# A change to a kernel

A Trainium2 kernel in Tile for eight cores. Each change is traced through the code before it is run; then its result is given, and at the end why.

## The inputs

From the reference program:

~~~python
kernel_name = 'mk_recurrent_d1_jaxref_r2_ae2d22'
~~~

The reference program's inputs, by name, type and shape, before any split over the cores:

~~~text
L0_attn_x: bfloat16 [4, 1024, 1024]
L0_attn_wq: bfloat16 [1024, 1024]
L0_attn_wk: bfloat16 [256, 1024]
L0_attn_wv: bfloat16 [256, 1024]
L0_attn_wo: bfloat16 [1024, 1024]
L0_ffn_in_gamma: bfloat16 [1024]
L0_ffn_in_beta: bfloat16 [1024]
L0_ffn_agg_w: bfloat16 [1024, 1024]
L0_ffn_agg_b: bfloat16 [1024]
L0_ffn_pn_gamma: bfloat16 [1024]
L0_ffn_pn_beta: bfloat16 [1024]
L0_ffn_d1_w: bfloat16 [1024, 4096]
L0_ffn_d1_b: bfloat16 [4096]
L0_ffn_d2_w: bfloat16 [4096, 1024]
L0_ffn_d2_b: bfloat16 [1024]
L0_ffn_bc_w: bfloat16 [1024, 1024]
L0_ffn_bc_b: bfloat16 [1024]
L0_ffn_gate_w: bfloat16 [1024, 1024]
L0_ffn_gate_b: bfloat16 [1024]
L0_ffn_out_gamma: bfloat16 [1024]
L0_ffn_out_beta: bfloat16 [1024]
~~~

## The kernel

This version passes the check below.

~~~python
import ml_dtypes
import numpy as np
import concourse.bass as bass
from concourse import mybir
from concourse import dve_ops
from concourse.libnrt import ArmIdentity
from concourse.kernels.custom_comms.operand import get_peer_info
from concourse.masks import make_identity
BF = mybir.dt.bfloat16
F32 = mybir.dt.float32
OP = mybir.AluOpType
AF = mybir.ActivationFunctionType
AX = mybir.AxisListType
ENG = mybir.EngineType
GROUPS = [list(range(8))]
ISQ = float(1.0 / np.sqrt(32.0))
ARM_PA = {a.logical: a.pa for a in (ArmIdentity(k, n=128) for k in range(128))}
ALL8 = ("core_a", "core_b", "hbm")
def input_shard_spec():
    return {
        "L0_attn_x": (("core_a", "core_b"), None, None),
        "L0_attn_wq": ("hbm", None),
        "L0_attn_wk": ("hbm", None),
        "L0_attn_wv": ("hbm", None),
        "L0_attn_wo": ("hbm", None),
        "L0_ffn_agg_w": (None, "hbm"),
        "L0_ffn_agg_b": ("hbm",),
        "L0_ffn_d1_w": (None, ALL8),
        "L0_ffn_d1_b": (ALL8,),
        "L0_ffn_d2_w": (ALL8, None),
        "L0_ffn_bc_w": (None, "hbm"),
        "L0_ffn_bc_b": ("hbm",),
        "L0_ffn_gate_w": (None, "hbm"),
        "L0_ffn_gate_b": ("hbm",),
        "L0_ffn_out_gamma": ("hbm",),
        "L0_ffn_out_beta": ("hbm",),
    }
def _tables():
    hd = 32
    theta = 1.0 / 10000.0 ** (np.arange(0, hd, 2, dtype=np.float32) / hd)
    fr = np.arange(1024, dtype=np.float32)[:, None] * theta[None, :]
    cos, sin = np.cos(fr), np.sin(fr)
    cT = np.repeat(cos.T, 2, axis=0)
    sT = np.repeat(sin.T, 2, axis=0)
    cT = np.tile(cT, (4, 1)).astype(np.float32)
    sT = np.tile(sT, (4, 1)).astype(np.float32)
    R = np.zeros((128, 128), np.float32)
    for i in range(64):
        R[2 * i + 1, 2 * i] = -1.0
        R[2 * i, 2 * i + 1] = 1.0
    W = np.zeros((128, 2, 2, 128), np.float32)
    for s in range(2):
        for q in range(128):
            k = s * 64 + q % 64 + 1
            W[q, s, 0, :] = np.where(np.arange(128) < k, -32768.0, 0.0)
            W[q, s, 1, :] = np.where(np.arange(128) >= k, 1.0, 0.0)
    W = W.reshape(128, 512)
    oh = np.zeros((8, 128, 4), np.float32)
    for r in range(8):
        oh[r, :, r // 2] = 1.0
    return cT, sT, R, W, oh
def kernel(tc, ins, outs):
    nc = tc.nc
    out = outs[0]
    V, A, G, PE, SP = nc.vector, nc.scalar, nc.gpsimd, nc.tensor, nc.sync
    cT, sT, R, W, oh = _tables()
    t_cos = nc.inline_tensor(cT, name="t_cos")
    t_sin = nc.inline_tensor(sT, name="t_sin")
    t_R = nc.inline_tensor(R.astype(ml_dtypes.bfloat16), name="t_R")
    t_W = nc.inline_tensor(W.astype(ml_dtypes.bfloat16), name="t_W")
    pad = np.zeros((2, 32, 1024), ml_dtypes.bfloat16)
    pad[0, 0, :] = 1.0
    t_pad = nc.inline_tensor(pad, name="t_pad")
    t_oh = nc.inline_tensor(oh, name="t_oh")
    recv = [nc.dram_tensor(f"recv_out{c}", [4, 256, 1024], BF) for c in range(4)]
    x = ins["L0_attn_x"][0]
    with (
        tc.sbuf_pool(name="const", bufs=1) as cp,
        tc.sbuf_pool(name="work", bufs=2) as wp,
        tc.psum_pool(name="psb", bufs=3) as pb,
        tc.psum_pool(name="psa", bufs=1) as pa,
        tc.psum_pool(name="psf", bufs=1) as pf,
        tc.manual_schedule(),
    ):
        TORD = [7, 6, 5, 4, 3, 2, 1, 0]
        xr = cp.tile([128, 8, 1024], BF, name="xr", tag="big")
        wkraw = cp.tile([128, 1024], BF, name="wkraw")
        A.dma_start(out=wkraw[:], in_=ins["L0_attn_wk"][:, :])
        for t in TORD:
            SP.dma_start(out=xr[:, t, :], in_=x[t * 128:(t + 1) * 128, :])
        wqraw = cp.tile([128, 4, 1024], BF, name="wqraw", tag="braw")
        for m in range(4):
            SP.dma_start(out=wqraw[:, m, :], in_=ins["L0_attn_wq"][m * 128:(m + 1) * 128, :])
        wvraw = cp.tile([128, 1024], BF, name="wvraw")
        A.dma_start(out=wvraw[:], in_=ins["L0_attn_wv"][:, :])
        Rb = cp.tile([128, 128], BF, name="Rb")
        A.dma_start(out=Rb[:], in_=t_R[:, :])
        pid = nc.sync.partition_id()
        hoff = (pid % 2) * 512
        ooff = 512 - (pid % 2) * 512
        ones_row = cp.tile([1, 128], BF, name="ones_row")
        V.memset(ones_row[:], 1.0)
        mhalf = cp.tile([128, 8], F32, name="mhalf")
        V.memset(mhalf[:], -0.5)
        ident = cp.tile([128, 128], BF, name="ident")
        make_identity(nc, ident[:])
        ones_f = cp.tile([128, 128], F32, name="ones_f")
        V.memset(ones_f[:], 1.0 / 1024.0)
        def colvec(nm, n):
            tl = cp.tile([128, n], BF, name="cv_" + nm)
            SP.dma_start(out=tl[:], in_=ins["L0_ffn_" + nm].rearrange("(k p) -> p k", p=128))
            return tl
        def load_w(nm, k):
            a = ins["L0_ffn_" + nm]
            tl = cp.tile([128, k, a.shape[1]], BF, name="w_" + nm, tag="w_" + nm.replace("bc", "agg"))
            SP.dma_start(out=tl[:], in_=a.rearrange("(k p) n -> p k n", p=128))
            return tl
        ing, inb = colvec("in_gamma", 8), colvec("in_beta", 8)
        aggw = load_w("agg_w", 8)
        aggb = colvec("agg_b", 4)
        cosT = cp.tile([128, 1024], F32, name="cosT")
        SP.dma_start(out=cosT[:], in_=t_cos[:, :])
        sinT = cp.tile([128, 1024], F32, name="sinT")
        SP.dma_start(out=sinT[:], in_=t_sin[:, :])
        ohs = cp.tile([128, 4], F32, name="ohs")
        SP.dma_start(out=ohs[:], in_=t_oh[bass.ds(pid, 1), :, :].rearrange("o p b -> p (o b)"))
        png, pnb = colvec("pn_gamma", 8), colvec("pn_beta", 8)
        d1b, d2b = colvec("d1_b", 4), colvec("d2_b", 8)
        d1w = load_w("d1_w", 8)
        kaug = cp.tile([128, 4, 1024], BF, name="kaug")
        qaug = cp.tile([128, 8, 1024], BF, name="qaug")
        for r in range(2):
            SP.dma_start(out=kaug[64 * r + 32:64 * r + 64, :, :],
                         in_=t_pad[0, :, :].rearrange("p (x q) -> p x q", x=1).to_broadcast([32, 4, 1024]))
            SP.dma_start(out=qaug[64 * r + 32:64 * r + 64, :, :],
                         in_=t_pad[1, :, :].rearrange("p (x q) -> p x q", x=1).to_broadcast([32, 8, 1024]))
        Wb = cp.tile([128, 512], BF, name="Wb")
        SP.dma_start(out=Wb[:], in_=t_W[:, :])
        UL = Wb[:].rearrange("p (s w i) -> p s w i", s=2, w=2)
        d2w = load_w("d2_w", 4)
        late = {}
        gw = late["gw"] = load_w("gate_w", 8)
        rows = late["rows"] = cp.tile([1, 2, 512], BF, name="rows")
        SP.dma_start(out=rows[:, 0, :], in_=ins["L0_ffn_gate_b"].rearrange("(o n) -> o n", o=1))
        SP.dma_start(out=rows[:, 1, :], in_=ins["L0_ffn_bc_b"].rearrange("(o n) -> o n", o=1))
        def tpose(blocks, pool=None, tag="b"):
            pt = (pool or pb).tile([128, len(blocks) * 128], BF, name="pt", tag=tag)
            for i, b in enumerate(blocks):
                PE.transpose(pt[:, i * 128:(i + 1) * 128], b, ident[:])
            return pt
        wkT = cp.tile([128, 8, 128], BF, name="wkT")
        wvT = cp.tile([128, 8, 128], BF, name="wvT")
        wqT = cp.tile([128, 8, 512], BF, name="wqT", tag="bT")
        xnT = cp.tile([128, 8, 1024], BF, name="xnT")
        mv = cp.tile([128, 8, 2], F32, name="mv")
        rstd = cp.tile([128, 8], F32, name="rstd")
        def wq_tp(m):
            pt = tpose([wqraw[:, m, k * 128:(k + 1) * 128] for k in range(8)])
            A.copy(out=wqT[:, :, m * 128:(m + 1) * 128], in_=pt[:].rearrange("p (k o) -> p k o", k=8))
        wsrc = cp.tile([128, 512], BF, name="wsrc")
        G.memset(wsrc[:], 0.0)
        def warm(n):
            ps = pf.tile([128, 512], F32, name="warm", tag="f")
            for i in range(n):
                PE.matmul(ps[:], lhsT=wsrc[:, 0:128], rhs=wsrc[:], start=True, stop=True)
        def stats(t):
            st = wp.tile([128, 2, 6], F32, name="st", bufs=3)
            for i in range(2):
                V.bn_stats(out=st[:, i, :], in_=xr[:, t, i * 512:(i + 1) * 512])
            V.bn_aggr(out=mv[:, t, :], in_=st[:])
            ve = wp.tile([128, 1], F32, name="ve", bufs=3)
            V.tensor_scalar(out=ve[:], in0=mv[:, t, 1:2], scalar1=1e-5, scalar2=None, op0=OP.add)
            G.tensor_tensor(out=rstd[:, t:t + 1], in0=ve[:], in1=mhalf[:, 0:1], op=OP.pow)
        def norm(t):
            xn = wp.tile([128, 1024], BF, name="xn")
            V.tensor_scalar(out=xn[:], in0=xr[:, t, :], scalar1=mv[:, t, 0:1], scalar2=rstd[:, t:t + 1],
                            op0=OP.subtract, op1=OP.mult)
            pt = tpose([xn[:, k * 128:(k + 1) * 128] for k in range(8)])
            A.copy(out=xnT[:, :, t * 128:(t + 1) * 128], in_=pt[:].rearrange("p (k q) -> p k q", k=8))
        def rsqrt(dst, src, n, eps):
            ve2 = wp.tile([128, n], F32, name="ve2")
            V.tensor_scalar(out=ve2[:], in0=src, scalar1=eps, scalar2=None, op0=OP.add)
            G.tensor_tensor(out=dst, in0=ve2[:], in1=mhalf[:, 0:n], op=OP.pow)
        def ln_cols(src2, nb, gam, bet, dst):
            V.tensor_tensor(out=src2[:, 1], in0=src2[:, 0], in1=src2[:, 0], op=OP.mult)
            yield
            ps = lnreg[:, 0:16 * nb]
            PE.matmul(ps, lhsT=ones_f[:], rhs=src2[:].rearrange("p s k b -> p (s k b)"), start=False, stop=True,
                      skip_group_check=True)
            yield
            mm = wp.tile([128, 2, nb], F32, name="mm")
            V.tensor_reduce(out=mm[:], in_=ps.rearrange("p (s k b) -> p s b k", s=2, k=8), axis=AX.X, op=OP.add)
            V.memset(ps, 0.0)
            va = wp.tile([128, nb], F32, name="va")
            V.tensor_tensor(out=va[:], in0=mm[:, 0, :], in1=mm[:, 0, :], op=OP.mult)
            V.tensor_tensor(out=va[:], in0=mm[:, 1, :], in1=va[:], op=OP.subtract)
            rs = wp.tile([128, nb], F32, name="rs")
            rsqrt(rs[:], va[:], nb, 1e-6)
            tt = wp.tile([128, 8, nb], F32, name="lntt")
            V.tensor_tensor(out=tt[:], in0=src2[:, 0], in1=mm[:, 0:1, :].to_broadcast([128, 8, nb]), op=OP.subtract)
            yield
            V.tensor_tensor(out=tt[:], in0=tt[:], in1=rs[:].rearrange("p (o b) -> p o b", o=1).to_broadcast([128, 8, nb]), op=OP.mult)
            V.tensor_tensor(out=tt[:], in0=tt[:], in1=gam[:].rearrange("p (k o) -> p k o", o=1).to_broadcast([128, 8, nb]), op=OP.mult)
            V.tensor_tensor(out=dst, in0=tt[:], in1=bet[:].rearrange("p (k o) -> p k o", o=1).to_broadcast([128, 8, nb]), op=OP.add)
            yield
        def gather_all(dst, src, expected=5000):
            with tc.collective(replica_groups=GROUPS, shared_outs=[dst], sems=1) as cc:
                inc = cc.remote_dma_broadcast_einops(dst, src, remote_sem=cc.sems[0], repeat="R p f -> S p R f")
                cc.wait_inc(cc.sems[0], inc, acquire=[dst], expected_ns=expected)
        fq = []
        cur = [None]
        def fstep():
            if cur[0] is None:
                if not fq:
                    return False
                cur[0] = fq.pop(0)
            if next(cur[0], "end") == "end":
                cur[0] = None
            return True
        def fdrain():
            while fstep():
                pass
        def urgent(g):
            fq.insert(0, g)
        accb = pa.tile([128, 512], F32, name="accb", tag="acc")
        V.memset(accb[:, 396:512], 0.0)
        lnreg, dreg, ereg = accb[:, 396:460], accb[:, 460:476], accb[:, 476:508]
        def ffn():
            xl = cp.tile([128, 2, 8, 1], F32, name="xl")
            V.tensor_copy(out=xl[:, 0], in_=xnT[:, :, 1023:1024])
            xln = cp.tile([128, 8, 1], BF, name="xln")
            yield from ln_cols(xl, 1, ing, inb, xln[:])
            ps = dreg[:, 0:4]
            for m in range(4):
                for k in range(8):
                    PE.matmul(ps[:, m:m + 1], lhsT=aggw[:, k, m * 128:(m + 1) * 128], rhs=xln[:, k, :],
                              start=False, stop=(k == 7), skip_group_check=True)
            yield
            th0 = cp.tile([128, 4], F32, name="th0")
            V.tensor_tensor(out=th0[:], in0=ps, in1=aggb[:], op=OP.add)
            V.memset(ps, 0.0)
            thall = cp.tile([128, 8, 4], F32, name="thall")
            gather_all(thall[:], th0[:])
            for _ in range(GAP):
                yield
            T2 = cp.tile([128, 2, 8, 4], F32, name="T2")
            thv = thall[:].rearrange("p (b h) m -> p h m b", h=2)
            for h in range(2):
                V.tensor_copy(out=T2[:, 0, 4 * h:4 * h + 4, :], in_=thv[:, h])
            for step in range(4):
                tb = wp.tile([128, 8, 4], BF, name="tb")
                yield from ln_cols(T2, 4, png, pnb, tb[:])
                ps = dreg.rearrange("p (a b) -> p a b", b=4)
                for m in range(4):
                    for k in range(8):
                        PE.matmul(ps[:, m, :], lhsT=d1w[:, k, m * 128:(m + 1) * 128], rhs=tb[:, k, :],
                                  start=False, stop=(k == 7), skip_group_check=True)
                yield
                hb = wp.tile([128, 4, 4], F32, name="hb")
                V.tensor_tensor(out=hb[:], in0=ps, in1=d1b[:].rearrange("p (k o) -> p k o", o=1).to_broadcast([128, 4, 4]), op=OP.add)
                V.memset(ps, 0.0)
                hg = wp.tile([128, 4, 4], BF, name="hg")
                A.activation(out=hg[:], in_=hb[:], func=AF.Gelu)
                yield
                yield
                ps = ereg.rearrange("p (a b) -> p a b", b=4)
                for mo in range(8):
                    for k in range(4):
                        PE.matmul(ps[:, mo, :], lhsT=d2w[:, k, mo * 128:(mo + 1) * 128], rhs=hg[:, k, :],
                                  start=False, stop=(k == 3), skip_group_check=True)
                yield
                part = cp.tile([128, 32], F32, name=f"part{step}")
                V.tensor_copy(out=part[:], in_=ps.rearrange("p k b -> p (k b)"))
                V.memset(ps, 0.0)
                allp = cp.tile([128, 8, 32], F32, name=f"allp{step}")
                gather_all(allp[:], part[:])
                for _ in range(GAP):
                    yield
                red = wp.tile([128, 8, 4], F32, name="red")
                V.tensor_reduce(out=red[:].rearrange("p k b -> p (k b)"), in_=allp[:].rearrange("p r f -> p f r"), axis=AX.X, op=OP.add)
                V.tensor_tensor(out=red[:], in0=red[:], in1=d2b[:].rearrange("p (k o) -> p k o", o=1).to_broadcast([128, 8, 4]), op=OP.add)
                V.tensor_tensor(out=T2[:, 0], in0=T2[:, 0], in1=red[:], op=OP.add)
            sel = wp.tile([128, 8, 4], F32, name="sel")
            V.tensor_tensor(out=sel[:], in0=T2[:, 0], in1=ohs[:].rearrange("p (o b) -> p o b", o=1).to_broadcast([128, 8, 4]), op=OP.mult)
            tsel = wp.tile([128, 8], F32, name="tsel")
            V.tensor_reduce(out=tsel[:], in_=sel[:], axis=AX.X, op=OP.add)
            trep = wp.tile([128, 8, 128], BF, name="trep", tag="xn")
            V.tensor_copy(out=trep[:], in_=tsel[:].rearrange("p (k o) -> p k o", o=1).to_broadcast([128, 8, 128]))
            yield
            bch = cp.tile([128, 512], BF, name="bch")
            def bc_gen():
                ps = pf.tile([128, 512], F32, name="bcps", tag="f")
                for k in range(8):
                    PE.matmul(ps[:], lhsT=trep[:, k, :], rhs=late["bcw"][:, k, :], start=(k == 0), stop=False)
                    if k % 3 == 2:
                        yield
                PE.matmul(ps[:], lhsT=ones_row[:], rhs=late["rows"][:, 1, :], start=False, stop=True)
                A.mul(out=bch[:], in_=ps[:], mul=0.5)
                late["bch"] = True
            og, ob, xh = late["og"], late["ob"], late["xh"]
            G.tensor_scalar(out=og[:], in0=og[:], scalar1=0.5, scalar2=None, op0=OP.mult)
            G.tensor_scalar(out=ob[:], in0=ob[:], scalar1=0.5, scalar2=None, op0=OP.mult)
            urgent(bc_gen())
            while "bch" not in late or late.get("gated", 0) < 8:
                yield
            yield
            oo = late["oo"]
            st2 = cp.tile([128, 8, 2], F32, name="st2")
            nmr = cp.tile([128, 8], F32, name="nmr")
            V.scalar_tensor_tensor(out=nmr[:], in0=mv[:, :, 0], scalar=-1.0, in1=rstd[:], op0=OP.mult, op1=OP.mult)
            def bn(t):
                st = wp.tile([128, 6], F32, name="st6")
                V.bn_stats(out=st[:], in_=oo[:, t, :])
                V.bn_aggr(out=st2[:, t, :], in_=st[:])
            prev = None
            for t in TORD2:
                xnh = wp.tile([128, 512], BF, name="xnh")
                A.activation(out=xnh[:], in_=xh[:, t, :], func=AF.Identity, scale=rstd[:, t:t + 1], bias=nmr[:, t:t + 1])
                o1 = wp.tile([128, 512], BF, name="o1")
                V.scalar_tensor_tensor(out=o1[:], in0=oo[:, t, :], scalar=1.0, in1=bch[:], op0=OP.add, op1=OP.mult)
                G.tensor_tensor(out=oo[:, t, :], in0=o1[:], in1=xnh[:], op=OP.add)
                yield
                if prev is not None:
                    bn(prev)
                prev = t
                yield
            bn(prev)
            stall = cp.tile([128, 8, 16], F32, name="stall")
            gather_all(stall[:], st2[:].rearrange("p t s -> p (t s)"))
            for _ in range(GAP):
                yield
            stsel = cp.tile([128, 16, 8], F32, name="stsel")
            V.tensor_tensor(out=stsel[:].rearrange("p f (b h) -> p f b h", h=2), in0=stall[:].rearrange("p (b h) f -> p f b h", h=2),
                            in1=ohs[:].rearrange("p (x b y) -> p x b y", x=1, y=1).to_broadcast([128, 16, 4, 2]), op=OP.mult)
            stsum = cp.tile([128, 16], F32, name="stsum")
            V.tensor_reduce(out=stsum[:], in_=stsel[:], axis=AX.X, op=OP.add)
            ssv = stsum[:].rearrange("p (t s) -> p t s", s=2)
            gm = cp.tile([128, 8], F32, name="gm")
            gd = cp.tile([128, 8], F32, name="gd")
            gv = cp.tile([128, 8], F32, name="gv")
            V.tensor_scalar(out=gm[:], in0=ssv[:, :, 0], scalar1=0.5, scalar2=None, op0=OP.mult)
            V.tensor_tensor(out=gd[:], in0=st2[:, :, 0], in1=gm[:], op=OP.subtract)
            V.tensor_tensor(out=gd[:], in0=gd[:], in1=gd[:], op=OP.mult)
            V.scalar_tensor_tensor(out=gv[:], in0=ssv[:, :, 1], scalar=0.5, in1=gd[:], op0=OP.mult, op1=OP.add)
            grs = cp.tile([128, 8], F32, name="grs")
            rsqrt(grs[:], gv[:], 8, 1e-6)
            yield
            yield
            ngm = cp.tile([128, 8], F32, name="ngm")
            V.scalar_tensor_tensor(out=ngm[:], in0=gm[:], scalar=-1.0, in1=grs[:], op0=OP.mult, op1=OP.mult)
            us = []
            for t in TORD2:
                u = wp.tile([128, 512], BF, name="u", bufs=4)
                A.activation(out=u[:], in_=oo[:, t, :], func=AF.Identity, scale=grs[:, t:t + 1], bias=ngm[:, t:t + 1])
                G.tensor_tensor(out=u[:], in0=u[:], in1=og[:], op=OP.mult)
                G.tensor_tensor(out=u[:], in0=u[:], in1=ob[:], op=OP.add)
                us.append((t, u))
                yield
                if len(us) == 3:
                    silu(oo, *us.pop(0))
                yield
            while us:
                yield
                silu(oo, *us.pop(0))
            late["gate"] = True
        def silu(oo, t, u):
            th = wp.tile([128, 512], BF, name="th")
            A.activation(out=th[:], in_=u[:], func=AF.Tanh)
            V.scalar_tensor_tensor(out=oo[:, t, :], in0=th[:], scalar=1.0, in1=u[:], op0=OP.add, op1=OP.mult)
        def late_loads():
            late["bcw"] = load_w("bc_w", 8)
        def late_loads2():
            xh = late["xh"] = cp.tile([128, 8, 512], BF, name="xh")
            SP.dma_start(out=xh[:], in_=x.rearrange("(t p) f -> p t f", p=128)[:, :, bass.ds(hoff, 512)])
            og = late["og"] = cp.tile([128, 512], BF, name="og")
            ob = late["ob"] = cp.tile([128, 512], BF, name="ob")
            SP.dma_start(out=og[:], in_=ins["L0_ffn_out_gamma"].rearrange("(o n) -> o n", o=1).to_broadcast([128, 512]))
            SP.dma_start(out=ob[:], in_=ins["L0_ffn_out_beta"].rearrange("(o n) -> o n", o=1).to_broadcast([128, 512]))
        def late_loads3():
            woraw = late["woraw"] = cp.tile([128, 4, 2, 512], BF, name="woraw", tag="braw")
            wov = ins["L0_attn_wo"].rearrange("(m p) f -> p m f", p=128)
            SP.dma_start(out=woraw[:, :, 0, :], in_=wov[:, :, bass.ds(hoff, 512)])
            SP.dma_start(out=woraw[:, :, 1, :], in_=wov[:, :, bass.ds(ooff, 512)])
        def proj(wT_of_k, c, dst, pool, tag, pool2, tag2):
            cs = slice(c * 512, (c + 1) * 512)
            ps = pool.tile([128, 512], F32, name="pj", tag=tag)
            for k in range(8):
                PE.matmul(ps[:], lhsT=wT_of_k(k), rhs=xnT[:, k, cs], start=(k == 0), stop=(k == 7))
                if k == 3:
                    yield
            raw = wp.tile([128, 512], BF, name="qraw")
            A.copy(out=raw[:], in_=ps[:])
            t1 = wp.tile([128, 512], F32, name="t1")
            G.tensor_tensor(out=t1[:], in0=raw[:], in1=cosT[:, cs], op=OP.mult)
            yield
            ps2 = pool2.tile([128, 512], F32, name="pj2", tag=tag2)
            PE.matmul(ps2[:], lhsT=Rb[:], rhs=raw[:], start=True, stop=True)
            t2 = wp.tile([128, 512], F32, name="t2")
            V.tensor_tensor(out=t2[:], in0=ps2[:], in1=sinT[:, cs], op=OP.mult)
            qn = wp.tile([128, 512], BF, name="qn")
            G.tensor_tensor(out=qn[:], in0=t1[:], in1=t2[:], op=OP.add)
            dst(qn, cs)
        def k_store(qn, cs):
            for m in range(4):
                for s in range(2):
                    SP.dma_start(out=kaug[64 * s:64 * s + 32, m, cs], in_=qn[32 * m:32 * m + 32, :])
        def kproj(c):
            return proj(lambda k: wkT[:, k, :], c, k_store, pf, "f", pb, "b")
        def qproj(m, c, pool2, tag2):
            def q_store(qn, cs):
                for r in range(4):
                    SP.dma_start(out=qaug[64 * (r % 2):64 * (r % 2) + 32, 2 * m + r // 2, cs], in_=qn[32 * r:32 * r + 32, :])
                late["q", m, c] = True
            return proj(lambda k: wqT[:, k, m * 128:(m + 1) * 128], c, q_store, pf, "f", pool2, tag2)
        V1 = cp.tile([128, 8, 4, 33], BF, name="V1")
        G.memset(V1[:, :, :, 32:33], 1.0)
        def vproj(hf):
            ps = pb.tile([128, 512], F32, name="pv", tag="b")
            for i in range(4):
                t = hf * 4 + i
                for k in range(8):
                    PE.matmul(ps[:, i * 128:(i + 1) * 128], lhsT=xnT[:, k, t * 128:(t + 1) * 128],
                              rhs=wvT[:, k, :], start=(k == 0), stop=(k == 7))
            A.copy(out=V1[:, hf * 4:hf * 4 + 4, :, 0:32],
                   in_=ps[:].rearrange("p (t m d) -> p t m d", t=4, m=4))
        def w_tp(raw_, dst):
            pt = tpose([raw_[:, k * 128:(k + 1) * 128] for k in range(8)])
            A.copy(out=dst[:].rearrange("p k o -> p (k o)"), in_=pt[:])
        GAP = 4
        TORD2 = [6, 7, 4, 5, 2, 3, 0, 1]
        ffn_gen = ffn()
        k1, q0, k0, q1 = kproj(1), qproj(0, 1, pb, "b"), kproj(0), qproj(1, 1, pb, "b")
        adv = lambda g: (lambda: next(g, None))
        side = {
            2: [lambda: wq_tp(0)],
            3: [lambda: w_tp(wvraw, wvT)],
            5: [adv(k1), adv(k1)],
            7: [adv(q0), adv(q0)],
            8: [adv(k1)],
            9: [lambda: vproj(1), adv(q0)],
        }
        warm(8)
        w_tp(wkraw, wkT)
        warm(10)
        for i in range(10):
            if i < 8:
                stats(TORD[i])
            if i >= 2:
                norm(TORD[i - 2])
            if i in (2, 3, 4):
                warm(3)
            if i >= 3:
                next(ffn_gen)
            for f in side.get(i, []):
                f()
        next(k0)
        next(k0)
        wq_tp(1)
        next(k0, None)
        next(ffn_gen)
        vproj(0)
        next(ffn_gen)
        next(q1)
        next(q1)
        next(ffn_gen)
        wq_tp(2)
        next(q1, None)
        next(ffn_gen)
        wq_tp(3)
        next(ffn_gen)
        def gate_mm(t):
            if "oo" not in late:
                late["oo"] = cp.tile([128, 16, 512], BF, name="oo", tag="big")
            oo = late["oo"]
            ps = pf.tile([128, 512], F32, name="gps", tag="f")
            for k in range(8):
                PE.matmul(ps[:], lhsT=xnT[:, k, t * 128:(t + 1) * 128], rhs=late["gw"][:, k, :], start=(k == 0), stop=False)
                if k % 3 == 2:
                    yield
            PE.matmul(ps[:], lhsT=ones_row[:], rhs=late["rows"][:, 0, :], start=False, stop=True)
            A.activation(out=oo[:, t, :], in_=ps[:], func=AF.Tanh, scale=0.5)
            late["gated"] = late.get("gated", 0) + 1
        def wo_tp(m):
            if "woT" not in late:
                late["woT"] = cp.tile([128, 8, 512], BF, name="woT", tag="bT")
            woT, woraw = late["woT"], late["woraw"]
            pt = tpose([woraw[:, m, k // 4, (k % 4) * 128:(k % 4 + 1) * 128] for k in range(8)], pf, "f")
            A.copy(out=woT[:, :, m * 128:(m + 1) * 128], in_=pt[:].rearrange("p (k o) -> p k o", k=8))
            yield
        for m in (2, 3):
            fq.append(qproj(m, 1, pf, "f"))
        fq += [gate_mm(t) for t in TORD2]
        fq += [qproj(m, 0, pf, "f") for m in range(4)]
        fq += [wo_tp(m) for m in range(4)]
        def to_partner(cc, dst, src):
            for arm in tc.SwitchCoreId([ENG.Pool], n=128):
                r = arm.logical % 8
                info = get_peer_info(arm.pa, ARM_PA[arm.logical - r + (r ^ 1)])
                nb = bin(info.peer_dma_mask).count("1")
                cc.remote_dma(dst, src, remote_sem=cc.sems[0], pid=info.peer_pid,
                              routing_id=info.peer_routing_id, dma_engine_mask=info.peer_dma_mask)
                cc.wait_inc(cc.sems[0], nb, acquire=[dst], expected_ns=4000)
        S_TILES = {
            0: [[(0, 0, 128, 0, True), (1, 0, 256, 128, True)]],
            1: [[(2, 0, 384, 0, True)], [(3, 0, 512, 0, True)]],
            2: [[(4, 0, 512, 0, False)], [(5, 0, 512, 0, False)], [(4, 512, 128, 0, True), (5, 512, 256, 128, True)]],
            3: [[(6, 0, 512, 0, False)], [(6, 512, 384, 0, True)], [(7, 0, 512, 0, False)], [(7, 512, 512, 0, True)]],
        }
        def s_units(c, p):
            m = p // 2
            while ("q", m, 1 if c >= 2 else 0) not in late:
                fstep()
            mneg = wp.tile([128, 2, 2], BF, name="mneg", bufs=3)
            mxc = wp.tile([128, 2, 2, 2], F32, name="mxc") if c >= 2 else None
            for ci, chunk in enumerate(S_TILES[c]):
                ps = pb.tile([128, 2, 512], F32, name="S", tag="b")
                for t, k0, n, off, last in chunk:
                    for r in range(2):
                        PE.matmul(ps[:, r, off:off + n], lhsT=qaug[64 * r:64 * r + 64, p, t * 128:(t + 1) * 128],
                                  rhs=kaug[64 * r:64 * r + 64, m, k0:k0 + n], start=True, stop=not last,
                                  skip_group_check=True)
                    if last:
                        for s in range(2):
                            for r in range(2):
                                PE.matmul(ps[:, r, off + n - 128 + 64 * s:off + n], lhsT=UL[64 * r:64 * r + 64, s, 0, :],
                                          rhs=UL[64 * r:64 * r + 64, s, 1, 64 * s:128], start=False, stop=(s == 1),
                                          skip_group_check=True)
                for t, k0, n, off, last in chunk:
                    q = t - 2 * c
                    dst = mxc[:, k0 // 512, :, q:q + 1] if c >= 2 else mneg[:, :, q:q + 1]
                    V.tensor_reduce(out=dst, in_=ps[:, :, off:off + n], axis=AX.X, op=OP.max, negate=True)
                if ci == len(S_TILES[c]) - 1:
                    if c >= 2:
                        V.tensor_tensor(out=mneg[:], in0=mxc[:, 0], in1=mxc[:, 1], op=OP.min)
                    for r in range(2):
                        for qt in range(2):
                            q0 = c * 256 + qt * 128
                            (A if c == 0 and r else SP).dma_start(out=qaug[64 * r + 32:64 * r + 33, p, q0:q0 + 128],
                                                                  in_=mneg[:, r, qt:qt + 1])
                yield
        acc3 = accb[:, 0:396].rearrange("p (i t r d) -> p i t r d", i=3, t=2, r=2)
        pvq = []
        def t_units(i, c, p):
            m = p // 2
            acc = acc3[:, i % 3]
            for kp in range(c + 1):
                diag = kp == c
                n = 384 if diag else 512
                ps = pb.tile([128, 2, 512], F32, name="ST", tag="b")
                for jj in range(2):
                    j = 2 * kp + jj
                    q0 = c * 256 + (128 if diag and jj else 0)
                    N = 128 if diag and jj else 256
                    for r in range(2):
                        PE.matmul(ps[:, r, 256 * jj:256 * jj + N], lhsT=kaug[64 * r:64 * r + 64, m, j * 128:(j + 1) * 128],
                                  rhs=qaug[64 * r:64 * r + 64, p, q0:q0 + N], start=True, stop=not diag,
                                  skip_group_check=True)
                    if diag:
                        for s in range(2):
                            for r in range(2):
                                iw = 64 + 64 * s
                                PE.matmul(ps[:, r, 256 * jj:256 * jj + iw], lhsT=UL[64 * r:64 * r + 64, s, 1, :],
                                          rhs=UL[64 * r:64 * r + 64, s, 0, 0:iw], start=False, stop=(s == 1),
                                          skip_group_check=True)
                P = wp.tile([128, 2, 512], BF, name="P", bufs=5)
                A.activation(out=P[:, :, 0:n], in_=ps[:, :, 0:n], func=AF.Exp, scale=ISQ)
                pvq.append((c, p, kp, P, acc))
                yield
        ystate = {}
        def pv(c, p, kp, P, acc):
            m = p // 2
            diag = kp == c
            for jj in range(2):
                j = 2 * kp + jj
                for r in range(2):
                    for qt in range(2):
                        if diag and jj == 1 and qt == 0:
                            continue
                        off = 256 if (diag and jj) else 256 * jj + 128 * qt
                        PE.matmul(acc[:, qt, r, :], lhsT=P[:, r, off:off + 128], rhs=V1[:, j, m, :],
                                  start=(j == 0 and r == 0 and qt == 0), stop=(j == 2 * c + qt),
                                  skip_group_check=True)
            if not diag:
                return
            if p == 0:
                ystate[c] = wp.tile([128, 2, 512], BF, name="ytok")
            rl = wp.tile([128, 2, 2, 1], F32, name="rl")
            V.reciprocal(out=rl[:], in_=acc[:, :, :, 32:33])
            V.tensor_tensor(out=ystate[c][:, :, 64 * p:64 * p + 64].rearrange("p t (r d) -> p t r d", r=2),
                            in0=acc[:, :, :, 0:32], in1=rl[:].to_broadcast([128, 2, 2, 32]), op=OP.mult)
            if p == 7:
                finish_group(c)
        pend, sent = [], []
        clock = [0]
        late_at = {2: late_loads2, 4: late_loads, 6: late_loads3}
        def finish_group(c):
            def gen():
                ytok = ystate[c]
                pt = pf.tile([128, 4, 2, 128], BF, name="pty", tag="f")
                for m in range(4):
                    for t in range(2):
                        PE.transpose(pt[:, m, t, :], ytok[:, t, m * 128:(m + 1) * 128], ident[:])
                yT = late["oo"][:, 8 + 2 * c:10 + 2 * c, :].rearrange("p a b -> p (a b)").rearrange("p (m q) -> p m q", m=4)
                A.copy(out=yT.rearrange("p m q -> p (m q)"), in_=pt[:].rearrange("p m t q -> p (m t q)"))
                yTo = cp.tile([128, 4, 256], BF, name=f"yTo{c}")
                with tc.collective(replica_groups=GROUPS, shared_outs=[yTo[:]], sems=1, alternate_barrier_sems=True) as cc:
                    to_partner(cc, yTo[:], yT)
                pend.append((clock[0], c, yT, yTo))
                yield
            urgent(gen())
        ov = out.rearrange("b (t p) f -> b p t f", p=128)
        def out_group(c, yT, yTo):
            xh, oo, woT = late["xh"], late["oo"], late["woT"]
            fin = wp.tile([128, 2, 512], BF, name="fin")
            for tt in range(2):
                t = 2 * c + tt
                ps = pf.tile([128, 512], F32, name="wops", tag="f")
                for k in range(8):
                    src = yT if k < 4 else yTo
                    PE.matmul(ps[:], lhsT=src[:, k % 4, tt * 128:(tt + 1) * 128], rhs=woT[:, k, :], start=(k == 0), stop=(k == 7))
                    if k % 3 == 2:
                        yield
                sg = wp.tile([128, 512], BF, name="sg")
                V.tensor_tensor(out=sg[:], in0=ps[:], in1=oo[:, t, :], op=OP.mult)
                V.tensor_tensor(out=fin[:, tt, :], in0=sg[:], in1=xh[:, t, :], op=OP.add)
                yield
            rv = recv[c].rearrange("b (t p) f -> b p t f", p=128)
            with tc.collective(replica_groups=GROUPS, shared_outs=[recv[c][:]], sems=1, alternate_barrier_sems=True) as cc:
                for arm in tc.SwitchCoreId([ENG.Pool], n=128):
                    r = arm.logical % 8
                    if r:
                        info = get_peer_info(arm.pa, ARM_PA[arm.logical - r])
                        cc.remote_dma(rv[r // 2, :, :, (r % 2) * 512:(r % 2) * 512 + 512],
                                      fin[:], remote_sem=cc.sems[0], pid=info.peer_pid,
                                      routing_id=info.peer_routing_id, dma_engine_mask=info.peer_dma_mask)
                    else:
                        cc.wait_entry_barrier(synchronizes=[recv[c][:]])
                        tot = 0
                        for q in range(1, 8):
                            tot += bin(get_peer_info(ARM_PA[arm.logical + q], arm.pa).peer_dma_mask).count("1")
                        cc.wait_inc(cc.sems[0], tot, acquire=[recv[c][:]], expected_ns=8000)
            sent.append((clock[0], c, fin))
        def store_group(c, fin):
            rows = slice(c * 256, c * 256 + 256)
            with tc.If(pid == 0):
                SP.dma_start(out=ov[0, :, 2 * c:2 * c + 2, 0:512], in_=fin[:])
                SP.dma_start(out=out[0, rows, 512:1024], in_=recv[c][0, :, 512:1024])
                SP.dma_start(out=out[1:4, rows, :], in_=recv[c][1:4, :, :])
        def post(final=False):
            if pend and "gate" in late and (final or clock[0] - pend[0][0] >= 5):
                fq.insert(0, out_group(*pend.pop(0)[1:]))
            if sent and (final or clock[0] - sent[0][0] >= 8):
                store_group(*sent.pop(0)[1:])
        its = [(c, p) for c in (3, 2, 1, 0) for p in range(8)]
        def s_stream():
            for i, (c, p) in enumerate(its):
                for _ in s_units(c, p):
                    yield
                done[0] = i
        def t_stream():
            for i, (c, p) in enumerate(its):
                need = i + (1 if c >= 2 else 3)
                while done[0] < min(need, len(its) - 1):
                    next(ss, None)
                yield from t_units(i, c, p)
        done = [-1]
        ss, ts = s_stream(), t_stream()
        while True:
            clock[0] += 1
            live = False
            for h in range(2):
                next(ss, None)
                if next(ts, "end") != "end":
                    live = True
                if h == 0:
                    if pvq and pvq[0][0] == 0:
                        pv(*pvq.pop(0))
                    fstep()
                next(ffn_gen, None)
            while len(pvq) > (1 if live else 0):
                last = pvq[0][2] == pvq[0][0]
                pv(*pvq.pop(0))
                if last and live and len(pvq) <= 2:
                    break
            fstep()
            next(ffn_gen, None)
            if clock[0] in late_at:
                late_at[clock[0]]()
            post()
            if not live:
                break
        for _ in ffn_gen:
            fstep()
        fdrain()
        while pend or sent:
            post(True)
            fdrain()
~~~

## The check

Each version is built for the chip and then run in the instruction-level simulator with its race detector on. The run must end, and the outputs must be finite and agree with the reference within bounds. A version can fail by a data race, a semaphore race, a deadlock, NaN or inf, wrong values, a read of memory that it has not written, or a refusal by the build. The simulator fills memory that was never written with NaN and refuses most reads of bytes that still belong to an earlier tile. Tile gives a tile its slot at its first write; tiles of one tag take their slots in the order in which the code first writes them, while other ready work may be reordered; a deadlock over slots is found when the kernel is built. The race detector takes semaphore waits and drains, with what follows from them, as order. Queue order serves between TensorE's matmuls and transposes, except in the row-tile case below; on another engine it does not order a compute instruction's write after an earlier compute instruction's read, whatever the distance. It also counts as data races, when nothing orders them, two engines on one PSUM bank and 32-partition quadrant, reads included; two matmuls from different row tiles of one tiling mode into one bank and quadrant; and two Pool instructions in which different Q7 cores both read or both write the same 16 partitions, the cores being counted from each operand's start partition. A wait on an engine's compute instruction covers its earlier compute instructions. Most reads of SBUF or PSUM bytes last written under another tensor's name are refused, padding included.

## Change 1, to the kernel above

~~~diff
--- before.py
+++ after.py
@@ -68,8 +68,8 @@
     t_sin = nc.inline_tensor(sT, name="t_sin")
     t_R = nc.inline_tensor(R.astype(ml_dtypes.bfloat16), name="t_R")
     t_W = nc.inline_tensor(W.astype(ml_dtypes.bfloat16), name="t_W")
-    pad = np.zeros((2, 32, 1024), ml_dtypes.bfloat16)
-    pad[0, 0, :] = 1.0
+    pad = np.zeros((32, 1024), ml_dtypes.bfloat16)
+    pad[0, :] = 1.0
     t_pad = nc.inline_tensor(pad, name="t_pad")
     t_oh = nc.inline_tensor(oh, name="t_oh")
     recv = [nc.dram_tensor(f"recv_out{c}", [4, 256, 1024], BF) for c in range(4)]
@@ -89,8 +89,9 @@
         for t in TORD:
             SP.dma_start(out=xr[:, t, :], in_=x[t * 128:(t + 1) * 128, :])
         wqraw = cp.tile([128, 4, 1024], BF, name="wqraw", tag="braw")
-        for m in range(4):
+        def wq_load(m):
             SP.dma_start(out=wqraw[:, m, :], in_=ins["L0_attn_wq"][m * 128:(m + 1) * 128, :])
+        wq_load(0)
         wvraw = cp.tile([128, 1024], BF, name="wvraw")
         A.dma_start(out=wvraw[:], in_=ins["L0_attn_wv"][:, :])
         Rb = cp.tile([128, 128], BF, name="Rb")
@@ -115,6 +116,7 @@
             tl = cp.tile([128, k, a.shape[1]], BF, name="w_" + nm, tag="w_" + nm.replace("bc", "agg"))
             SP.dma_start(out=tl[:], in_=a.rearrange("(k p) n -> p k n", p=128))
             return tl
+        late = {}
         ing, inb = colvec("in_gamma", 8), colvec("in_beta", 8)
         aggw = load_w("agg_w", 8)
         aggb = colvec("agg_b", 4)
@@ -122,27 +124,32 @@
         SP.dma_start(out=cosT[:], in_=t_cos[:, :])
         sinT = cp.tile([128, 1024], F32, name="sinT")
         SP.dma_start(out=sinT[:], in_=t_sin[:, :])
+        wq_load(1)
         ohs = cp.tile([128, 4], F32, name="ohs")
         SP.dma_start(out=ohs[:], in_=t_oh[bass.ds(pid, 1), :, :].rearrange("o p b -> p (o b)"))
-        png, pnb = colvec("pn_gamma", 8), colvec("pn_beta", 8)
-        d1b, d2b = colvec("d1_b", 4), colvec("d2_b", 8)
-        d1w = load_w("d1_w", 8)
         kaug = cp.tile([128, 4, 1024], BF, name="kaug")
         qaug = cp.tile([128, 8, 1024], BF, name="qaug")
         for r in range(2):
             SP.dma_start(out=kaug[64 * r + 32:64 * r + 64, :, :],
-                         in_=t_pad[0, :, :].rearrange("p (x q) -> p x q", x=1).to_broadcast([32, 4, 1024]))
-            SP.dma_start(out=qaug[64 * r + 32:64 * r + 64, :, :],
-                         in_=t_pad[1, :, :].rearrange("p (x q) -> p x q", x=1).to_broadcast([32, 8, 1024]))
+                         in_=t_pad[:, :].rearrange("p (x q) -> p x q", x=1).to_broadcast([32, 4, 1024]))
         Wb = cp.tile([128, 512], BF, name="Wb")
         SP.dma_start(out=Wb[:], in_=t_W[:, :])
         UL = Wb[:].rearrange("p (s w i) -> p s w i", s=2, w=2)
-        d2w = load_w("d2_w", 4)
-        late = {}
-        gw = late["gw"] = load_w("gate_w", 8)
-        rows = late["rows"] = cp.tile([1, 2, 512], BF, name="rows")
-        SP.dma_start(out=rows[:, 0, :], in_=ins["L0_ffn_gate_b"].rearrange("(o n) -> o n", o=1))
-        SP.dma_start(out=rows[:, 1, :], in_=ins["L0_ffn_bc_b"].rearrange("(o n) -> o n", o=1))
+        png, pnb = colvec("pn_gamma", 8), colvec("pn_beta", 8)
+        d1b, d2b = colvec("d1_b", 4), colvec("d2_b", 8)
+        d1w = load_w("d1_w", 8)
+        def q_pad(p):
+            for r in range(2):
+                G.memset(qaug[64 * r + 32:64 * r + 64, p, :], 0.0)
+        def load_d2():
+            wq_load(2)
+            late["d2w"] = load_w("d2_w", 4)
+        def load_gate():
+            wq_load(3)
+            late["gw"] = load_w("gate_w", 8)
+            rows = late["rows"] = cp.tile([1, 2, 512], BF, name="rows")
+            SP.dma_start(out=rows[:, 0, :], in_=ins["L0_ffn_gate_b"].rearrange("(o n) -> o n", o=1))
+            SP.dma_start(out=rows[:, 1, :], in_=ins["L0_ffn_bc_b"].rearrange("(o n) -> o n", o=1))
         def tpose(blocks, pool=None, tag="b"):
             pt = (pool or pb).tile([128, len(blocks) * 128], BF, name="pt", tag=tag)
             for i, b in enumerate(blocks):
@@ -266,7 +273,7 @@
                 ps = ereg.rearrange("p (a b) -> p a b", b=4)
                 for mo in range(8):
                     for k in range(4):
-                        PE.matmul(ps[:, mo, :], lhsT=d2w[:, k, mo * 128:(mo + 1) * 128], rhs=hg[:, k, :],
+                        PE.matmul(ps[:, mo, :], lhsT=late["d2w"][:, k, mo * 128:(mo + 1) * 128], rhs=hg[:, k, :],
                                   start=False, stop=(k == 3), skip_group_check=True)
                 yield
                 part = cp.tile([128, 32], F32, name=f"part{step}")
@@ -397,15 +404,19 @@
             PE.matmul(ps2[:], lhsT=Rb[:], rhs=raw[:], start=True, stop=True)
             t2 = wp.tile([128, 512], F32, name="t2")
             V.tensor_tensor(out=t2[:], in0=ps2[:], in1=sinT[:, cs], op=OP.mult)
+            if dst is None:
+                G.tensor_tensor(out=kn[:, cs], in0=t1[:], in1=t2[:], op=OP.add)
+                return
             qn = wp.tile([128, 512], BF, name="qn")
             G.tensor_tensor(out=qn[:], in0=t1[:], in1=t2[:], op=OP.add)
             dst(qn, cs)
-        def k_store(qn, cs):
+        kn = cp.tile([128, 1024], BF, name="kn")
+        def k_store():
             for m in range(4):
                 for s in range(2):
-                    SP.dma_start(out=kaug[64 * s:64 * s + 32, m, cs], in_=qn[32 * m:32 * m + 32, :])
+                    SP.dma_start(out=kaug[64 * s:64 * s + 32, m, :], in_=kn[32 * m:32 * m + 32, :])
         def kproj(c):
-            return proj(lambda k: wkT[:, k, :], c, k_store, pf, "f", pb, "b")
+            return proj(lambda k: wkT[:, k, :], c, None, pf, "f", pb, "b")
         def qproj(m, c, pool2, tag2):
             def q_store(qn, cs):
                 for r in range(4):
@@ -455,19 +466,24 @@
                 f()
         next(k0)
         next(k0)
-        wq_tp(1)
+        q_pad(0)
         next(k0, None)
+        k_store()
         next(ffn_gen)
         vproj(0)
+        load_d2()
+        wq_tp(1)
         next(ffn_gen)
         next(q1)
         next(q1)
         next(ffn_gen)
+        q_pad(1)
+        next(q1, None)
+        load_gate()
+        next(ffn_gen)
         wq_tp(2)
-        next(q1, None)
         next(ffn_gen)
         wq_tp(3)
-        next(ffn_gen)
         def gate_mm(t):
             if "oo" not in late:
                 late["oo"] = cp.tile([128, 16, 512], BF, name="oo", tag="big")
@@ -592,7 +608,8 @@
                 finish_group(c)
         pend, sent = [], []
         clock = [0]
-        late_at = {2: late_loads2, 4: late_loads, 6: late_loads3}
+        late_at = {3: late_loads2, 5: late_loads, 7: late_loads3}
+        pads = [2, 3, 4, 5, 6, 7]
         def finish_group(c):
             def gen():
                 ytok = ystate[c]
@@ -684,6 +701,8 @@
                     break
             fstep()
             next(ffn_gen, None)
+            if pads:
+                q_pad(pads.pop(0))
             if clock[0] in late_at:
                 late_at[clock[0]]()
             post()
~~~

### Trace

**Step 1. The diff, hunk by hunk.**
- `pad` becomes `[32, 1024]`; only the kaug pattern stays, and `t_pad` loses its leading index.
- `wq_load(m)` replaces the loop over four DMAs into `wqraw` (tag "braw"); m=0 is issued at once.
- `late = {}` moves up.
- `wq_load(1)` follows sinT. The two DMAs padding `qaug` partitions 32-63 and 96-127 for all eight p go away. The png, pnb, d1b, d2b and d1w loads move after Wb.
- `q_pad(p)` is new: Pool memsets those partitions for one p. `load_d2` and `load_gate` defer d2w, gw, rows and wq_load(2), (3).
- The ffn step reads `late["d2w"]`.
- `proj` with `dst is None` writes the new tile `kn` (2 KiB per partition); `k_store()` becomes one pass over whole rows.
- The prologue is reordered: q_pad(0), k_store, load_d2, q_pad(1), load_gate.
- `late_at` moves from 2, 4, 6 to 3, 5, 7, and `pads = [2, ..., 7]` is created.
- The main loop runs `q_pad(pads.pop(0))` once per clock, near the clock's end.

**Step 2. The kaug pad.** `t_pad[:, :].rearrange("p (x q) -> p x q", x=1).to_broadcast([32, 4, 1024])` gives row 0 as ones and rows 1-31 as zeros, into partitions 32-63 and 96-127. It fills all four m. The contents match the old index 0.

**Step 3. Is each wqraw slice loaded before its transpose?** wq_tp(0) runs at i=2, after wq_load(0). wq_load(1) is in the preamble, before wq_tp(1). `load_d2()` issues wq_load(2) and precedes wq_tp(2); `load_gate()` issues wq_load(3) and precedes wq_tp(3). The reads follow their writes in program order, so Tile adds the waits.

**Step 4. Does q1 find its weights?** q1 is qproj(1, 1) and reads wqT columns 128-255. `wq_tp(1)` now follows `load_d2()` and still stands before the first `next(q1)`.

**Step 5. Is d2w present when ffn reads it?** The ffn yields are: four in ln_cols, one after the agg matmuls, four GAP, four in ln_cols of step 0, one after d1, and two after Gelu. That makes sixteen, so the d2 matmuls run on the 17th `next`. Seven nexts happen for i=3..9 and one more after k_store, so eight precede `load_d2()`. The key exists in time.

**Step 6. kn.** kproj(1) gets two nexts at i=5 and one at i=8, which ends it: `kn[:, 512:1024]` is written. kproj(0) gets two nexts and then `next(k0, None)`, which writes `kn[:, 0:512]`. `k_store()` comes right after and reads all 1024 columns. Every kaug data row is therefore written before the S units. The Pool operands t1, t2 and kn are all in SBUF, as the Trainium skill's PSUM page requires of GpSimd.

**Step 7. Gate operands and late loads.** `load_gate` runs before fq is first stepped, so gw and rows exist for gate_mm. Fsteps before wo_tp: two q generators, eight gates and four more q generators of about three steps each, roughly 42. At about two a clock that is well past clock 7, and the forced steps of `s_units` only cover queue entries up to the q tile it needs. `late["og"]` is read after all four ffn steps, far later than clock 3, and bcw later than clock 5.

**Step 8. q_pad operands.** `G.memset(qaug[64 * r + 32:64 * r + 64, p, :], 0.0)` starts at partition 32 or 96, covers 32 partitions, and lies in SBUF. The two memsets touch disjoint Q7 cores (2-3 and 6-7). The operand is legal.

**Step 9. Is each pad written before the S matmul of its p?** The reader is `lhsT=qaug[64 * r:64 * r + 64, p, t * 128:(t + 1) * 128]`, which takes all 64 partitions, pad rows included. The q_store DMAs write only `64 * (r % 2):64 * (r % 2) + 32`. The mneg DMA writes only row 32, and only after the last chunk. With the old DMA gone, q_pad is the sole initial writer of the pad rows.

Before the loop, q_pad(0) and q_pad(1) have run. Clock 1 goes as follows.
- h=0: `next(ss, None)` runs s_units(3, 0) chunk 0.
- `next(ts)` enters i=0, with c=3 and `need = i + (1 if c >= 2 else 3)` = 1. done[0] is -1.
- `next(ss, None)` three times: p=0 chunks 1, 2, 3.
- A fourth: s_units(3, 0) ends, done[0]=0, and the same call goes on to s_units(3, 1) chunk 0.
- 0 < 1 still holds: chunks 1, 2, 3 of p=1.
- One more: s_units(3, 1) ends, done[0]=1, and the generator does not stop there. It has no yield between `done[0] = i` and the next pair, so it enters s_units(3, 2) and runs chunk 0 up to its yield.

For p=2, m=1. `late["q", 1, 1]` was set by q1, so the while loop does not hold it back. Chunk 0 is `(6, 0, 512, 0, False)`: the matmul reads `qaug[0:64, 2, 768:896]` and `qaug[64:128, 2, 768:896]`.

**Step 10. Has anything written those pad rows by then?** The first `q_pad(pads.pop(0))` with p=2 stands after both h rounds, the pvq loop, fstep and `next(ffn_gen)` of clock 1. At h=1, `next(ss)` even emits chunk 1 of p=2 (`(6, 512, 384, 0, True)`) before it. The memset is later in program order, so Tile makes it wait for these reads rather than the reverse. Partitions 32-63 and 96-127 of qaug for p=2 are unwritten when read. qaug has its own tag in a bufs=1 pool, so no earlier write under its name fills them.

**Step 11. Does the other operand mask the gap?** kaug's pad row 32 is 1 and the rest are 0. NaN times 1, and NaN times 0, are both NaN, so every column of the S tile for t=6 would be NaN. The maximum and mneg would follow, then the exponent. Nothing discards these values.

**Step 12. Later p.** From clock 2 the S stream runs about two chunks a clock, four chunks per p, while one pad is written per clock. The pads for p=3 onward get ahead. The one miss is p=2, in chunks 0 and 1.

**Step 13. Weighing.** The S matmul of (c=3, p=2), chunk 0, should be met first. It reads qaug bytes that nothing has written, on every schedule, since the write comes later in program order. The NaN that follows is the same fault seen one instruction on, so E is the near alternative. The other moves close. The forecast is a failure by a read of never-written memory.

Verdict before the run: it reads memory that it has not written, or goes out of bounds (chance of passing: 3 in 100).

### Result

The version read memory that it had not written, or went out of bounds.

~~~text
concourse.bass_interp.WorkerFailure: Worker process crashed during simulation: 1 (exit code 1), 2 (exit code 1), 3 (exit code 1), 4 (exit code 1), 5 (exit code 1), 6 (exit code 1), 7 (exit code 1), 8 (exit code 1)
Worker 1 raised RuntimeError: Attempt to read data for sbuf tensor qaug_157 (id: 23) accessed memory that's partially uninitialized
(The other workers' errors are in this exception's `raised`, and on stderr.)
~~~

## Trying a fix

Step 10 found it: `qaug_157` is `qaug`, whose p=2 pad rows clock 1 reads before `q_pad(2)`. Pad 2 belongs before the loop. Step 8 miscounts cores: Pool memsets from partitions 32 and 96 use cores 0-1, clashing with full-width Pool writes; Vector has no such cores.

~~~diff
--- before.py
+++ after.py
@@ -141,5 +141,5 @@
         def q_pad(p):
             for r in range(2):
-                G.memset(qaug[64 * r + 32:64 * r + 64, p, :], 0.0)
+                V.memset(qaug[64 * r + 32:64 * r + 64, p, :], 0.0)
         def load_d2():
             wq_load(2)
@@ -479,4 +479,5 @@
         next(ffn_gen)
         q_pad(1)
+        q_pad(2)
         next(q1, None)
         load_gate()
@@ -610,5 +611,5 @@
         clock = [0]
         late_at = {3: late_loads2, 5: late_loads, 7: late_loads3}
-        pads = [2, 3, 4, 5, 6, 7]
+        pads = [3, 4, 5, 6, 7]
         def finish_group(c):
             def gen():
~~~

Pads 0 to 2 now precede the loop. Pad 3 is written at the end of clock 1, and its first S read comes in clock 3; pads 4 to 7 stay further ahead. The Vector memsets start at 32 and 96, cover 32 partitions each and take no extra space. No Pool write starts off partition 0 any more. The remaining risk is a fault in the deferred loads or in `kn` that the first one hid, which the trace makes unlikely. Chance of passing: 87 in 100.

The patched version passed the check.

The run confirms that writing pad 2 before the loop cures the refused read; the patched version was not run on a chip. It gives up Pool as the engine of the pads. Moving them to Vector was not tested alone, so "clashing with full-width Pool writes" is not shown: step 8 does miscount the cores, but a race also needs two such Pool instructions that nothing orders, and no message reported one.

## Why change 1 failed

The deciding rule, that most reads of never-written bytes are refused, a matmul's among them, comes from the check. The first kernel's preamble DMAs from `t_pad[1, :, :]` protected the same matmul.

On a chip the rows would hold bytes that this kernel did not write. Finite ones would mostly meet kaug zeros or shift a whole query row, whereas NaN or huge ones could spoil it. Not run.

The trace in hindsight. The forecast was right. Steps 9 and 10 decided it. Step 12 holds on recount: in the failing version q_pad(3) ends clock 2, and p=3 chunk 0 opens clock 3.

Step 8 is false in "disjoint Q7 cores (2-3 and 6-7)": cores count from the operand's start partition, so both 32-partition memsets use cores 0 and 1. Their partitions are disjoint, so the two do not clash with each other. Against a full-width Pool write the cores on those partitions differ, so order has to come from elsewhere; the step did not look at that.

Step 9 is false in "writes only row 32": `qaug[64 * r + 32:64 * r + 33, ...]` writes rows 32 and 96. Step 11 makes the same slip in "kaug's pad row 32 is 1 and the rest are 0": the pad is loaded for both r, so row 96 holds ones too; the forecast does not turn on it.

The result settles that the read itself is refused before any NaN is reported. Step 11's NaN chain was not run.

To carry over. When a preamble initialisation is split into per-index writes spread over a loop, run the generators by hand through the first loop trip, including the index that a completion call slides into, and check that each index is written before its first read.
